# A change to a kernel

A Trainium2 kernel in raw Bass. Each change is traced through the code before it is run; then its result is given, and at the end why.

## The inputs

From the reference program:

~~~python
kernel_name = 'mk_dlrm_tower_d1_rec_r8_b34b01'
~~~

The reference program's inputs, by name, type and shape:

~~~text
r_dense_t: float32 [2048, 256]
ids: int32 [2048, 26]
tbl_0: float32 [1000, 64]
tbl_1: float32 [1000, 64]
tbl_2: float32 [1000, 64]
tbl_3: float32 [125000, 64]
tbl_4: float32 [12500, 64]
tbl_5: float32 [12500, 64]
tbl_6: float32 [12500, 64]
tbl_7: float32 [1000, 64]
tbl_8: float32 [12500, 64]
tbl_9: float32 [12500, 64]
tbl_10: float32 [1000, 64]
tbl_11: float32 [125000, 64]
tbl_12: float32 [125000, 64]
tbl_13: float32 [12500, 64]
tbl_14: float32 [12500, 64]
tbl_15: float32 [1000, 64]
tbl_16: float32 [1250, 64]
tbl_17: float32 [12500, 64]
tbl_18: float32 [1000, 64]
tbl_19: float32 [1000, 64]
tbl_20: float32 [1250, 64]
tbl_21: float32 [1000, 64]
tbl_22: float32 [1000, 64]
tbl_23: float32 [1250, 64]
tbl_24: float32 [1000, 64]
tbl_25: float32 [1250, 64]
W_top1: float32 [768, 512]
b_top1: float32 [512]
W_top2: float32 [512, 256]
b_top2: float32 [256]
W_top3: float32 [256, 1]
L0_rec_Wd: float32 [128, 256]
L0_rec_gd: float32 [128]
L0_rec_bd: float32 [128]
L0_rec_Ws: float32 [128, 64]
L0_rec_gs: float32 [128]
L0_rec_bs: float32 [128]
L0_rec_Wsi: float32 [32, 26]
L0_rec_gsi: float32 [32]
L0_rec_bsi: float32 [32]
L0_rec_Wl: float32 [512, 528]
L0_rec_gl: float32 [512]
L0_rec_bl: float32 [512]
~~~

## The kernel

This version passes the check below. Parts that the changes do not touch are left out, as marked.

~~~python
from contextlib import ExitStack
import numpy as np
import concourse.bass as bass
from concourse import mybir
F32 = mybir.dt.float32
F32R = mybir.dt.float32r
I32 = mybir.dt.int32
ALU = mybir.AluOpType
ACT = mybir.ActivationFunctionType
AX = mybir.AxisListType.X
EPS = 1e-5
VOCAB = [1000, 1000, 1000, 125000, 12500, 12500, 12500, 1000, 12500, 12500, 1000, 125000, 125000,
         12500, 12500, 1000, 1250, 12500, 1000, 1000, 1250, 1000, 1000, 1250, 1000, 1250]
B = 2048
NF = len(VOCAB)
D = 64
E = 128
NP = 32
DD = 256
ML = 512
USED = 384
H1, H2 = 512, 256
SQ = 4
GU = 8
SU = SQ * GU
UB = 4
SB = UB * SU
GB = UB * GU
NB = B // SB
NT = 13
PAIRS = (4, 3, 3, 3)
FIRST = (0, 4, 7, 10)
GN = 2 * NT
NG = NB * GN
HALF = SB // 2
SPAN = 6
UH = SU // 2
UNDER_WAY = 4
SLOTS = NP + 2
KC = 5
NK = 18
NKA = 11
ZROW = NP * SLOTS
PACK = 384
ZPAD = 3 + NP * (SLOTS + 1)
COL_SUM, COL_ONE, COL_ONES = 31, 63, 96
def pair_at(p, k):
    row, slot = divmod(p * SLOTS + 2 + p + k, SLOTS)
    if row >= NP or slot < 2 or slot - 2 == row:
        return None
    return max(row, slot - 2), min(row, slot - 2)
def interaction_rows():
    at = [pair_at(p, k + 1) for k in range(NK) for p in range(NP)]
    taken, rows = set(), []
    for pair in at:
        if pair is None or pair in taken:
            rows.append((-1, NP + 1, NP + 1))
# ... lines 58 to 63 left out
    assert len(taken) == NP * (NP - 1) // 2 and len(rows) == KC * 128
    return rows
def landings(j, one, batches):
    return 16 * len(range(one, 2 * PAIRS[j], UNDER_WAY)) * batches
def samples_of(t):
    return 128 * t // NF, (128 * t + 127) // NF
def parts_of_u(j):
    lo, hi = UH * j, UH * j + UH - 1
    parts = []
    for t in range(NT):
        first, last = samples_of(t)
        if first <= hi and last >= lo:
            parts.append((t, max(first, lo), min(last, hi)))
    assert parts[-1][0] < FIRST[j] + PAIRS[j]
    return parts
def dlrm_kernel(nc, a):
    scratch = nc.dram_tensor("products", (NB, 128, GB, SLOTS), F32, kind="Internal").ap()
    with ExitStack() as ctx:
        def sb(name, shape, dt=F32):
            return ctx.enter_context(nc.sbuf_tensor(name, shape, dt))
        def pb(name):
            return ctx.enter_context(nc.psum_tensor(name, [128, 512], F32))
        def sem(name):
            return ctx.enter_context(nc.semaphore(name))
# ... lines 88 to 133 left out
        index = sb("index", [128, NB, NT, 2], I32)
        rows = sb("rows", [128, UB, GU, D])
        et = sb("et", [128, GU // 2, 128])
        prod = sb("prod", [128, GU, D])
        var_e = sb("var_e", [128, GU])
        var_g = sb("var_g", [128, GU])
        sd_e = sb("sd_e", [128, GU])
        rs_e = sb("rs_e", [128, GU])
        rows_n = sb("rows_n", [128, NT, 2, D])
        ut_high = sb("ut_high", [128, UH * NP], F32R)
# ... lines 144 to 147 left out
        y_rs = sb("y_rs", [E, SU])
        feat = sb("feat", [E, UB, SU, SLOTS])
        zs = sb("zs", [128, 2, GU, SLOTS])
        dense_x = sb("dense_x", [128, DD])
        dt = sb("dt", [128, 2, 128])
        dt_all = sb("dt_all", [128, NB, 2, 128])
        x_stat = sb("x_stat", [128, 6])
        x_mv = sb("x_mv", [128, 2])
        x_sd = sb("x_sd", [128, 1])
        x_rs = sb("x_rs", [128, 1])
        x_hat = sb("x_hat", [128, E])
        x_g = sb("x_g", [128, E])
        x_full = sb("x_full", [128, E])
        zb = sb("zb", [128, ZPAD])
        zc = sb("zc", [128, KC * 128])
        zt_high = sb("zt_high", [128, KC, 128], F32R)
        zt_low = sb("zt_low", [128, KC, 128], F32R)
        l_stat = sb("l_stat", [128, 6])
        l_mv = sb("l_mv", [128, 2])
        l_sd = sb("l_sd", [128, 1])
        l_rs = sb("l_rs", [128, 1])
        z_hat = sb("z_hat", [128, USED])
        hz = sb("hz", [128, 3, 128])
        h1 = sb("h1", [128, 4, 128])
        h2 = sb("h2", [128, 2, 128])
        y_row = sb("y_row", [1, NB, SB])
        eps_col = sb("eps_col", [128, 1])
        p_t, p_q, p_u, p_z, p_a, p_b = (pb(n) for n in ("p_t", "p_q", "p_u", "p_z", "p_a", "p_b"))
        p_y = ctx.enter_context(nc.psum_tensor("p_y", [128, 1024], F32))
        skew = zb[:, 3:3 + NP * (SLOTS + 1)].rearrange("b (p k) -> b p k", k=SLOTS + 1)
        plain = zb[:, 0:ZROW].rearrange("b (p c) -> b p c", c=SLOTS)
        diagonals = skew.rearrange("b p k -> b k p")
        slot_first = plain.rearrange("b p c -> b c p")
        ids_first_in = sem("ids_first_in")
        ids_in = sem("ids_in")
        eye_in = sem("eye_in")
        base_in = sem("base_in")
        first_in = sem("first_in")
        wsi_in = sem("wsi_in")
        fold_in = sem("fold_in")
        w1z_in = sem("w1z_in")
        wl_in = sem("wl_in")
        x_weights_in = sem("x_weights_in")
        top_weights_in = sem("top_weights_in")
        nought_ready = sem("nought_ready")
        wc_done = sem("wc_done")
        wc_ready = sem("wc_ready")
        wy_done = sem("wy_done")
        wsi_ready = sem("wsi_ready")
        bs_picked = sem("bs_picked")
        c_picked = sem("c_picked")
        bias_chain = sem("bias_chain")
        bias_ready = sem("bias_ready")
        prepared = sem("prepared")
        units_ready = sem("units_ready")
        table_loaded = sem("table_loaded")
        bl_done = sem("bl_done")
        bl_ready = sem("bl_ready")
        fold_ready = sem("fold_ready")
        fold_done = sem("fold_done")
        wk_ready = sem("wk_ready")
        wk_summed = sem("wk_summed")
        wk_high_ready = sem("wk_high_ready")
        top_ready = sem("top_ready")
        gathered = [[sem(f"gathered{j}_{one}") for one in range(UNDER_WAY)] for j in range(UB)]
        index_ready = sem("index_ready")
        et_put = sem("et_put")
# ... lines 215 to 232 left out
        zs_ready = sem("zs_ready")
        z_stored = [sem(f"z_stored{m}") for m in range(2)]
        dense_x_in = sem("dense_x_in")
        dt_put = sem("dt_put")
        dt_ready = sem("dt_ready")
        x_done = sem("x_done")
        x_chain = sem("x_chain")
        x_var_ready = sem("x_var_ready")
        x_sd_ready = sem("x_sd_ready")
        x_ready = sem("x_ready")
        xt_done = sem("xt_done")
        xt_ready = sem("xt_ready")
        zb_in = [sem(f"zb_in{quarter}") for quarter in range(UB)]
        read_begun = sem("read_begun")
        sum_put = sem("sum_put")
        zc_ready = sem("zc_ready")
        zt_done = sem("zt_done")
        zt_ready = sem("zt_ready")
        zt_low_ready = sem("zt_low_ready")
        pack_done = sem("pack_done")
        pack_ready = sem("pack_ready")
        l_done = sem("l_done")
        l_stat_ready = sem("l_stat_ready")
        l_var_ready = sem("l_var_ready")
        l_sd_ready = sem("l_sd_ready")
        l_rs_ready = sem("l_rs_ready")
# ... lines 259 to 271 left out
        def after(eng, semaphore, count):
            if not isinstance(count, int) or count > 0:
                eng.wait_ge(semaphore, count)
        def stages(n):
            return n < NB, 1 <= n <= NB, 2 <= n
        def iterations(eng, body, peel=False):
            body(0, 0)
            body(1, 1)
            with eng.Fori(2, NB - 1 if peel else NB) as i:
                body(i, 2)
            if peel:
                body(NB - 1, NB - 1)
            body(NB, NB)
            body(NB + 1, NB + 1)
        def present(n, j):
            units, layer, _ = stages(n)
            return units, (layer if j < 1 else units), (layer if j < 2 else units)
        FOLD = ((0, 1, 2), (3, 4))
        assert [c for chunks in FOLD for c in chunks] == list(range(KC))
        N_FIRST, N_X, N_TOP = 5, 3, 5
        block = ctx.enter_context(nc.Block())
        @block.sync
        def _(sp):
# ... lines 295 to 298 left out
            sp.dma_start(gs_bs[:], a["gs_bs"]).then_inc(first_in, 16)
            sp.dma_start(row_pick[:], a["row_pick"]).then_inc(first_in, 16)
            sp.dma_start(row_mask[:], a["row_mask"]).then_inc(first_in, 16)
            sp.dma_start(eye[:], a["eye"]).then_inc(eye_in, 16)
            sp.dma_start(wsi[:], a["Wsi_rows"]).then_inc(wsi_in, 16)
            sp.dma_start(span_mask[:], a["span_mask"]).then_inc(wsi_in, 16)
            sp.dma_start(ids[:, 1:], a["ids"][:, 1:]).then_inc(ids_in, 16)
            dense = a["dense"].rearrange("(n b) d -> n b d", b=SB)
            def load_dense(i):
                sp.dma_start(dense_x[:], dense[i]).then_inc(dense_x_in, 16)
            def read_quarter(of, quarter, rows=range(SQ)):
                sp.sem_inc(read_begun, 1)
                for s in rows:
                    at = 32 * s + GU * quarter
                    sp.dma_start(plain[at:at + GU],
                                 scratch[of, 32 * s:32 * s + 32, GU * quarter:GU * quarter + GU, :].rearrange("p g c -> g p c")
                                 ).then_inc(zb_in[quarter], 16)
            def body(i, n):
                units, layer, top = stages(n)
                for j in range(UB):
                    if n == 0 and j == 3:
                        load_top()
                    if j == 2 and n < NB - 1:
                        sp.wait_ge(dt_put, i + 1)
                        load_dense(i + 1)
                    if present(n, j)[2]:
                        of, quarter = (i - 1 if j < 2 else i), (j - 2) % UB
                        if n < NB:
                            sp.wait_ge(zs_ready, UB * i + j - 1)
                            sp.dma_start(scratch[of, :, GU * quarter:GU * quarter + GU, :],
                                         zs[:, j % 2]).then_inc(z_stored[j % 2], 16)
                        if j < 2 and n < NB:
                            sp.wait_ge(z_stored[j % 2], 32 * i)
                            read_quarter(of, quarter)
                        if (n, j) == (NB, 1):
                            sp.wait_ge(z_stored[0], 32 * NB)
                            read_quarter(NB - 1, 2)
                            sp.wait_ge(z_stored[1], 32 * NB)
                            read_quarter(NB - 1, 3, range(2))
                        if j == 3:
                            if layer:
                                sp.wait_ge(zc_ready, 2 * i)
                                sp.sem_inc(read_begun, 1)
                            for m in range(2):
                                sp.wait_ge(z_stored[m], 32 * i + 16)
                                read_quarter(of, m)
            load_dense(0)
            sp.dma_start(wd[:], a["WdT"].rearrange("(c p) e -> p c e", p=128)).then_inc(x_weights_in, 16)
            sp.dma_start(gd_b[:], a["gd_rows"]).then_inc(x_weights_in, 16)
            sp.dma_start(bd_b[:], a["bd_rows"]).then_inc(x_weights_in, 16)
            sp.wait_ge(et_put, 1)
            sp.dma_start(w1z[:], a["W1"][0:USED, :].rearrange("(c p) m -> p c m", p=128)).then_inc(w1z_in, 16)
            sp.dma_start(gl_bl[:], a["gl_bl"]).then_inc(w1z_in, 16)
            sp.dma_start(pair_gb[:], a["pair_gb"]).then_inc(fold_in, 16)
            sp.dma_start(masks[:], a["masks"]).then_inc(fold_in, 16)
            sp.wait_ge(et_put, 2)
            sp.dma_start(wl[:], a["Wl_rows"].rearrange("(c p) m -> p c m", p=128)).then_inc(wl_in, 16)
            def load_top():
                sp.dma_start(b1[:], a["b1"]).then_inc(top_weights_in, 16)
                sp.dma_start(w1[:, 3:5, :], a["W1"][ML:ML + DD, :].rearrange("(c p) m -> p c m", p=128)
                             ).then_inc(top_weights_in, 16)
                sp.dma_start(w2[:], a["W2"].rearrange("(c p) m -> p c m", p=128)).then_inc(top_weights_in, 16)
                sp.dma_start(b2[:], a["b2"]).then_inc(top_weights_in, 16)
                sp.dma_start(w3[:], a["W3"]).then_inc(top_weights_in, 16)
# ... lines 363 to 368 left out
        def _(pool):
            for n in range(NB):
                for j in range(UB):
                    k = UB * n + j
                    if k < 2:
                        pool.wait_ge(index_ready, k + 1)
                    elif k == UB:
                        pool.wait_ge(index_ready, 3)
                    after(pool, rows_ready, k - UB + 1)
                    for g in range(2 * PAIRS[j]):
                        if g == 2:
                            after(pool, q_done, k - 1)
                        if g == 4:
                            after(pool, z_done, k - 3)
                        if g >= UNDER_WAY:
                            pool.wait_ge(gathered[j][g % UNDER_WAY], landings(j, g % UNDER_WAY, n) + 16 * (g // UNDER_WAY))
                        t = FIRST[j] + g // 2
                        pool.indirect_dma_start(
                            out=rows[:, j, g, :], out_offset=None, in_=a["table"],
                            in_offset=bass.IndirectOffsetOnAxis(ap=index[:, n, t, g % 2:g % 2 + 1], axis=0),
                        ).then_inc(gathered[j][g % UNDER_WAY], 16)
        @block.tensor
        def _(pe):
            def y_bank(n, h):
                return p_y[:, 512 * h:512 * h + 512] if n < NB else (p_t, p_q)[h][:]
            def hidden_1(n, m, chunks, out, start=True, stop=True):
                for c in chunks:
                    last = nc.tensor.matmul(out, w1[:, c, 128 * m:128 * m + 128],
                                            hz[:, c, :] if c < 3 else dt_all[:, n - 2, c - 3, :],
                                            start=start and c == chunks[0], stop=stop and c == chunks[-1])
                return last
            h1_banks = (p_t[:, 0:128], p_q[:, 0:128], p_z[:, 0:128], p_u[:, 0:128])
            def hidden_2(m, out):
                for c in range(4):
                    last = nc.tensor.matmul(out, w2[:, c, 128 * m:128 * m + 128], h1[:, c, :], start=c == 0, stop=c == 3)
                return last
            def turn_z_hat(i):
                pe.wait_ge(z_hat_ready, i - 1)
                for c in range(3):
                    last = nc.tensor.transpose(p_b[:, 128 * c:128 * c + 128], z_hat[:, 128 * c:128 * c + 128], eye[:])
                last.then_inc(hz_done, 1)
# ... lines 410 to 439 left out
            def body(i, n):
                units, layer, top = stages(n)
                for j in range(UB):
                    k = UB * i + j
                    now, lag1, lag2 = present(n, j)
                    if now:
                        for one in range(UNDER_WAY):
                            pe.wait_ge(gathered[j][one], landings(j, one, i + 1))
                        after(pe, et_ready, k)
                        for m in range(PAIRS[j]):
# ... lines 450 to 460 left out
                    if lag1:
# ... lines 462 to 464 left out
                        after(pe, ut_low_ready, k - 1)
                        of = (j - 1) % UB
                        parts = parts_of_u(of)
                        nc.tensor.matmul(p_u[:], nought[:, 0:128], nought[:], start=True, stop=False)
                        for at, (t, lo, hi) in enumerate(parts):
                            w = SPAN * t - samples_of(t)[0]
                            last = nc.tensor.matmul(
                                p_u[:, NP * (lo - UH * of):NP * (hi + 1 - UH * of)],
                                rows_n[:, t, :, :].rearrange("r h d -> r (h d)"),
                                wsi_c[:, w + lo:w + hi + 1, :].rearrange("r s p -> r (s p)"),
                                start=False, stop=at == len(parts) - 1)
                        last.then_inc(u_done, 1)
                    if now:
# ... lines 478 to 517 left out
                    if j == 3 and layer:
                        if n == 1:
                            pe.wait_ge(wk_summed, 1)
                        pe.wait_ge(zc_ready, 2 * i if n < NB else 2 * NB + 1)
                        if units:
                            pe.wait_ge(xt_ready, i + 1)
# ... lines 524 to 537 left out
                    if lag2:
                        pe.wait_ge(y_ready, UB * NB + 1 if (n, j) == (NB, 1) else k - 1)
                        pe.wait_ge(xt_ready, i if j < 2 else i + 1)
                        after(pe, zs_ready, k - 2)
                        for g in range(GU):
                            for s in range(SQ):
                                f = feat[:, (j - 2) % UB, GU * s + g, :]
                                last = nc.tensor.matmul(p_z[32 * s:32 * s + 32, SLOTS * g:SLOTS * g + SLOTS],
                                                        f[:, 2:SLOTS], f, start=True, stop=True)
                        last.then_inc(z_done, 1)
                    if n == 0 and j == 1:
# ... lines 549 to 607 left out
                    if j == 2 and n == NB + 1:
                        for c in range(4):
                            pe.wait_ge(h1_part_ready[c], 1)
                            for m, of in enumerate((p_y[:, 0:128], p_a[:, 128:256])):
                                last = nc.tensor.matmul(of, w2[:, c, 128 * m:128 * m + 128], h1[:, c, :],
                                                        start=c == 0, stop=c == 3)
                                if c == 3:
# ... lines 615 to 622 left out
        def _(act):
            def relu_1(m, of, signal=h1_ready):
                nc.scalar.activation(h1[:, m, :], of, ACT.Relu, bias=b1z[:, m:m + 1]).then_inc(signal, 1)
            def relu_2(m, of):
                nc.scalar.activation(h2[:, m, :], of[:, 128 * m:128 * m + 128], ACT.Relu, bias=b2[:, m:m + 1]).then_inc(h2_ready, 1)
            def put_out(i, of):
                nc.scalar.copy(y_row[:, i - 2, :], of[0:1, 256:384]).then_inc(out_ready, 1)
            act.wait_ge(units_ready, 1)
            nc.scalar.activation(x_sd[:], eps_col[:], ACT.Sqrt).then_inc(table_loaded, 1)
            act.wait_ge(table_loaded, 1)
            def body(i, n):
                units, layer, top = stages(n)
                for j in range(UB):
# ... lines 636 to 644 left out
                        after(act, out_done, i - 2)
                        relu_2(0, p_b)
                        relu_2(1, p_b)
                    if j == 0 and top and n < NB:
                        act.wait_ge(l_var_ready, i - 1)
                        nc.scalar.activation(l_sd[:], l_mv[:, 1:2], ACT.Sqrt, bias=eps_col[:]).then_inc(l_sd_ready, 1)
                    if lag1 and n < NB:
                        act.wait_ge(u_done, k)
                        after(act, y_done, k - 1)
                        nc.scalar.copy(ut_high[:], p_u[:]).then_inc(ut_high_ready, 1)
                    if j == 3 and layer:
                        for quarter in range(UB):
                            act.wait_ge(zb_in[quarter], 64 * i)
                        act.wait_ge(sum_put, i)
                        after(act, pack_done, i - 1)
                        upto = NK if n < NB else NKA
                        nc.scalar.copy(zc[:, 0:upto * NP].rearrange("b (k p) -> b k p", p=NP), diagonals[:, 0:upto, :]
                                       ).then_inc(zc_ready, 1)
                        if n < NB:
                            nc.scalar.copy(zc[:, NK * NP:].rearrange("b (k p) -> b k p", p=NP), slot_first[:, 0:2, :]
                                           ).then_inc(zc_ready, 1)
                    if j == 0 and units:
                        act.wait_ge(dt_put, i + 1)
                        after(act, x_done, i)
                        nc.scalar.copy(dt[:].rearrange("d c b -> d (c b)"), p_a[:, 0:DD]).then_inc(dt_ready, 1)
                        nc.scalar.copy(dt_all[:, i].rearrange("d c b -> d (c b)"), p_a[:, 0:DD]).then_inc(dt_ready, 1)
                    if j == 0 and top and n < NB:
                        act.wait_ge(hz_done, i - 1)
                        nc.scalar.copy(hz[:].rearrange("d c b -> d (c b)"), p_b[:, 0:USED]).then_inc(hz_ready, 1)
# ... lines 674 to 694 left out
                    if lag1:
                        act.wait_ge(y_done, k)
                        after(act, y_summed, k - 1)
                        if n < NB:
                            nc.scalar.activation(y_sq[:].rearrange("e b p -> e (b p)"), p_y[:], ACT.Square).then_inc(sq_ready, 1)
                        else:
                            for h, of in enumerate((p_t, p_q)):
                                nc.scalar.activation(y_sq[:, UH * h:UH * h + UH].rearrange("e b p -> e (b p)"), of[:], ACT.Square
                                                     ).then_inc(sq_ready, 1)
                    if j == 0 and n == NB:
                        act.wait_ge(y_summed, UB * NB + 1)
                        nc.scalar.activation(y_sd[:], y_sum[:], ACT.Sqrt, bias=eps_col[:], scale=1.0 / NP).then_inc(y_sd_ready, 1)
                    if lag2:
                        act.wait_ge(z_done, k - 1)
                        after(act, z_stored[j % 2], 16 * (2 * i + (j - 2) // 2))
                        nc.scalar.copy(zs[:, j % 2].rearrange("r g c -> r (g c)"), p_z[:, 0:GU * SLOTS]).then_inc(zs_ready, 1)
                    if lag2 and n == NB:
                        act.wait_ge(zs_ready, k - 1)
                        act.dma_start(scratch[NB - 1, :, GU * (2 + j):GU * (3 + j), :], zs[:, j]).then_inc(z_stored[j], 16)
                    if j == 3 and n == NB - 1:
                        act.wait_ge(u_done, UB * NB)
# ... lines 716 to 725 left out
                    if (n, j) in ((0, 3), (1, 1)):
                        if n == 1:
                            act.wait_ge(wk_summed, 1)
                        for c in range(KC - 1) if n == 0 else (KC - 1,):
                            act.wait_ge(wk_ready, c + 1)
                            nc.scalar.copy(wk_high[:, c, :], wk[:, c, :]).then_inc(wk_high_ready, 1)
                    if j == 1 and n == NB or j == 0 and n == NB + 1:
                        act.wait_ge(l_var_ready, i - 1)
                        nc.scalar.activation(l_sd[:], l_mv[:, 1:2], ACT.Sqrt, bias=eps_col[:]).then_inc(l_sd_ready, 1)
                        act.wait_ge(hz_done, i - 1)
                        nc.scalar.copy(hz[:].rearrange("d c b -> d (c b)"), p_b[:, 0:USED]).then_inc(hz_ready, 1)
                    if j == 1 and n == NB:
                        act.wait_ge(z_stored[1], 32 * NB)
                        for s in range(2, SQ):
                            at = 32 * s + GU * 3
                            act.dma_start(plain[at:at + GU],
                                          scratch[NB - 1, 32 * s:32 * s + 32, GU * 3:GU * UB, :].rearrange("p g c -> g p c")
                                          ).then_inc(zb_in[3], 16)
                    if j == 0 and n == NB + 1:
                        act.wait_ge(out_done, NB - 1)
                        put_out(NB, p_y[0:1, 512:])
                    if j == 2 and n == NB + 1:
                        act.wait_ge(h1_part_done, 1)
                        relu_1(0, p_t[:, 0:128], h1_part_ready[0])
                        act.wait_ge(h1_part_done, 3)
                        relu_1(2, p_z[:, 0:128], h1_part_ready[2])
                    if j == 3 and n == NB + 1:
                        act.wait_ge(h2_part_done, 1)
                        relu_2(0, p_y)
                        act.wait_ge(out_done, NB)
# ... lines 756 to 758 left out
        def _(dve):
# ... lines 760 to 763 left out
            nc.vector.tensor_tensor(index[:, 0, PAIRS[0]:, :], ids[:, 0, PAIRS[0]:, :], row_base[:, PAIRS[0]:, :], ALU.add
                                    ).then_inc(index_ready, 1)
            nc.vector.memset(eps_col[:], EPS).then_inc(prepared, 1)
            nc.vector.memset(gram[:], 0.0).then_inc(prepared, 1)
            nc.vector.memset(nought[:].bitcast(F32), 0.0).then_inc(nought_ready, 1)
            dve.wait_ge(wc_done, 1)
            nc.vector.tensor_copy(wc[:], p_b[:, 0:D]).then_inc(wc_ready, 1)
            nc.vector.tensor_scalar(wc_gs[:], p_b[:, 0:D].unsqueeze(1).to_broadcast([E, 2, D]), gs_bs[:, 0:1], None,
                                    ALU.mult).then_inc(wc_ready, 1)
            nc.vector.tensor_scalar(bs_pick[:], row_pick[:], gs_bs[:, 1:2], None, ALU.mult).then_inc(bs_picked, 1)
            nc.vector.memset(feat[:, :, :, 1], 1.0).then_inc(prepared, 1)
            nc.vector.memset(zb[:], 0.0).then_inc(prepared, 1)
            dve.wait_ge(wy_done, 1)
            nc.vector.tensor_copy(wy_high[:], p_t[:, 0:E]).then_inc(bias_chain, 1)
            for h in range(2):
                nc.vector.tensor_scalar(gram[D * h:D * h + D, D * h:D * h + D], p_q[D * h:D * h + D, 0:D], 1.0 / E,
                                        None, ALU.mult).then_inc(prepared, 1)
            dve.wait_ge(bias_chain, 1)
            nc.vector.tensor_tensor(wy_low[:], p_t[:, 0:E], wy_high[:].bitcast(F32), ALU.subtract).then_inc(prepared, 1)
            dve.wait_ge(wsi_in, 32)
            nc.vector.tensor_reduce(wsi_sum[:], wsi[:], AX, ALU.add).then_inc(prepared, 1)
            dve.wait_ge(prepared, 8)
            nc.vector.scalar_tensor_tensor(out=wsi_m[:], in0=wsi_sum[:].unsqueeze(2).to_broadcast([128, NT, NP]),
                                           scalar=-1.0 / NP, in1=wsi[:], op0=ALU.mult, op1=ALU.add).then_inc(prepared, 1)
            dve.wait_ge(prepared, 9)
            nc.vector.sem_inc(units_ready, 1)
            nc.vector.tensor_tensor(wsi_c[:].rearrange("r (t s) p -> r t s p", s=SPAN),
# ... lines 791 to 815 left out
            def prepare_fold():
                dve.wait_ge(fold_in, 32)
                for n, (u, v) in enumerate(((0, 1), (0, 3), (1, 2), (2, 3))):
                    nc.vector.tensor_tensor(pair_x[:, n, :], pair_gb[:, u, :], pair_gb[:, v, :], ALU.mult).then_inc(prepared, 1)
                dve.wait_ge(prepared, 13)
                for c in range(KC):
                    nc.vector.tensor_scalar(fold[:, c, :], masks[:, 0, c, :], pair_x[:, 1, c:c + 1], None, ALU.mult
                                            ).then_inc(prepared, 1)
                for m in (1, 2):
                    dve.wait_ge(prepared, 13 + KC * m)
                    for c in range(KC):
                        nc.vector.scalar_tensor_tensor(
                            out=fold[:, c, :], in0=masks[:, m, c, :], scalar=pair_x[:, m + 1, c:c + 1],
                            in1=fold[:, c, :], op0=ALU.mult, op1=ALU.add).then_inc(prepared, 1)
                dve.wait_ge(prepared, 28)
                nc.vector.sem_inc(fold_ready, 1)
                nc.vector.memset(skew[:, NP - 1:NP, 17], 1.0).then_inc(prepared, 1)
            def prepare_layers(part):
                if part == 0:
                    dve.wait_ge(bl_done, 1)
                    nc.vector.tensor_copy(bl_w1[:], p_b[:, 0:4]).then_inc(bl_ready, 1)
                    dve.wait_ge(w1z_in, 32)
                    for c in range(3):
                        nc.vector.tensor_scalar(w1[:, c, :], w1z[:, c, :], gl_bl[:, 0, c:c + 1], None, ALU.mult
                                                ).then_inc(prepared, 1)
                elif part == 1:
                    dve.wait_ge(wl_in, 16)
                    for c in range(KC):
                        nc.vector.tensor_scalar(wk[:, c, :], wl[:, c, :], pair_x[:, 0, c:c + 1], None, ALU.mult
                                                ).then_inc(wk_ready, 1)
                elif part == 2:
                    dve.wait_ge(fold_done, 1)
                    dve.wait_ge(wk_ready, KC)
                    nc.vector.tensor_tensor(wk[:, KC - 1, :], wk[:, KC - 1, :], p_b[:], ALU.add).then_inc(wk_summed, 1)
                    lower((0, 1))
                elif part == 3:
                    lower((2, 3))
                    dve.wait_ge(top_weights_in, 16 * N_TOP)
                    dve.wait_ge(bl_ready, 1)
                    nc.vector.tensor_tensor(b1z[:], bl_w1[:], b1[:], ALU.add).then_inc(prepared, 1)
                else:
                    lower((4,))
                    dve.wait_ge(prepared, 38)
                    nc.vector.sem_inc(top_ready, 1)
            def lower(chunks):
                for c in chunks:
                    dve.wait_ge(wk_high_ready, c + 1)
                    nc.vector.tensor_tensor(wk_low[:, c, :], wk[:, c, :], wk_high[:, c, :].bitcast(F32), ALU.subtract
                                            ).then_inc(prepared, 1)
            def relu_1(m, of, signal=h1_ready):
                nc.vector.tensor_scalar(h1[:, m, :], of, b1z[:, m:m + 1], 0.0, ALU.add, ALU.max).then_inc(signal, 1)
            def relu_2(m, of):
                nc.vector.tensor_scalar(h2[:, m, :], of[:, 128 * m:128 * m + 128], b2[:, m:m + 1], 0.0, ALU.add, ALU.max
                                        ).then_inc(h2_ready, 1)
            def normalize_layer(i):
                dve.wait_ge(l_done, i - 1)
                nc.vector.bn_stats(l_stat[:], p_b[:]).then_inc(l_stat_ready, 1)
                dve.wait_ge(top_weights_in, 16 * N_TOP)
                dve.wait_ge(l_stat_ready, i - 1)
                nc.vector.bn_aggr(l_mv[:], l_stat[:]).then_inc(l_var_ready, 1)
                dve.wait_ge(l_sd_ready, i - 1)
                nc.vector.reciprocal(l_rs[:], l_sd[:]).then_inc(l_rs_ready, 1)
                dve.wait_ge(l_rs_ready, i - 1)
                nc.vector.tensor_scalar(z_hat[:], p_b[:, 0:USED], l_mv[:, 0:1], l_rs[:], ALU.subtract, ALU.mult
                                ).then_inc(z_hat_ready, 1)
            def body(i, n):
                units, layer, top = stages(n)
                for j in range(UB):
# ... lines 884 to 914 left out
                        relu_2(0, p_y[:, 512:])
                        relu_2(1, p_y[:, 512:])
                    if j == 2 and n == NB + 1:
                        dve.wait_ge(h1_part_done, 2)
                        relu_1(1, p_q[:, 0:128], h1_part_ready[1])
                        dve.wait_ge(h1_part_done, 4)
                        relu_1(3, p_u[:, 0:128], h1_part_ready[3])
                    if j == 3 and n == NB + 1:
                        dve.wait_ge(h2_part_done, 2)
                        relu_2(1, p_a)
                    if j == 3 and n == NB:
                        for quarter in range(UB):
                            dve.wait_ge(zb_in[quarter], 64 * NB)
                        dve.wait_ge(pack_done, NB - 1)
                        nc.vector.tensor_copy(zc[:, NKA * NP:NK * NP].rearrange("b (k p) -> b k p", p=NP), diagonals[:, NKA:NK, :]
                                              ).then_inc(zc_ready, 1)
                        nc.vector.tensor_copy(zc[:, NK * NP:].rearrange("b (k p) -> b k p", p=NP), slot_first[:, 0:2, :]
                                              ).then_inc(zc_ready, 1)
                    if j == 3 and layer:
                        dve.wait_ge(pack_done, i)
                        after(dve, l_done, i - 1)
                        nc.vector.tensor_copy(zt_high[:, KC - 1, :], p_b[:, PACK:PACK + 128]).then_inc(pack_ready, 1)
                        dve.wait_ge(pack_ready, i)
                        nc.vector.tensor_tensor(zt_low[:, KC - 1, :], p_b[:, PACK:PACK + 128],
                                                zt_high[:, KC - 1, :].bitcast(F32), ALU.subtract).then_inc(zt_low_ready, 1)
                        dve.wait_ge(zt_ready, i)
                        nc.vector.tensor_tensor(zt_low[:, 0:KC - 1, :].rearrange("r c b -> r (c b)"), p_a[:],
                                                zt_high[:, 0:KC - 1, :].rearrange("r c b -> r (c b)").bitcast(F32),
                                                ALU.subtract).then_inc(zt_low_ready, 1)
                    if lag1:
                        if n < NB:
                            dve.wait_ge(sq_ready, k)
                            nc.vector.tensor_reduce(y_sum[:], y_sq[:], AX, ALU.add).then_inc(y_summed, 1)
                        else:
                            for h in range(2):
                                dve.wait_ge(sq_ready, UB * NB + h)
# ... lines 951 to 961 left out
                    if lag1:
# ... lines 963 to 966 left out
                        if n < NB:
                            nc.vector.tensor_tensor(feat[:, (j - 1) % UB, :, 2:SLOTS], p_y[:].rearrange("e (b p) -> e b p", p=NP),
                                                    y_rs[:].unsqueeze(2).to_broadcast([E, SU, NP]), ALU.mult).then_inc(y_ready, 1)
                        else:
                            for h, of in enumerate((p_t, p_q)):
                                nc.vector.tensor_tensor(feat[:, UB - 1, UH * h:UH * h + UH, 2:SLOTS],
                                                        of[:].rearrange("e (b p) -> e b p", p=NP),
                                                        y_rs[:, UH * h:UH * h + UH].unsqueeze(2).to_broadcast([E, UH, NP]),
                                                        ALU.mult).then_inc(y_ready, 1)
                    if j == 0 and units:
                        dve.wait_ge(x_sd_ready, i + 1)
                        nc.vector.reciprocal(x_rs[:], x_sd[:]).then_inc(x_chain, 1)
                        dve.wait_ge(x_chain, 4 * i + 2)
                        nc.vector.tensor_scalar(x_hat[:], p_a[:, 0:E], x_mv[:, 0:1], x_rs[:], ALU.subtract, ALU.mult
                                                ).then_inc(x_chain, 1)
                        dve.wait_ge(x_chain, 4 * i + 3)
                        nc.vector.tensor_tensor(x_g[:], x_hat[:], gd_b[:], ALU.mult).then_inc(x_chain, 1)
                        dve.wait_ge(x_chain, 4 * i + 4)
                        nc.vector.tensor_tensor(x_full[:], x_g[:], bd_b[:], ALU.add).then_inc(x_ready, 1)
                    if j == 3 and units:
                        after(dve, zc_ready, 2 * i)
                        nc.vector.tensor_reduce(skew[:, NP - 1:NP, 16], x_full[:], AX, ALU.add).then_inc(sum_put, 1)
                    if n == 0 and j == 1:
                        prepare_fold()
                    if n == 0 and 1 <= j < 3 or n == 1 and j == 0:
                        prepare_layers(j - 1 if n == 0 else 2)
                    if n == 1 and 1 <= j < 3:
                        prepare_layers(j + 2)
            iterations(dve, body, peel=True)
_TABLES = [f"tbl_{f}" for f in range(NF)]
def kernel(**inputs):
    import concourse.bacc as _bacc
    from concourse.bass_utils import run_bass_kernel_spmd as _run
    x = {k: np.asarray(v) for k, v in inputs.items()}
# ... lines 1001 to 1005 left out
    bsi = np.concatenate([x["L0_rec_bsi"], np.array([0.0, 0.0], np.float32)])
    at = np.arange(NT * 128)
    wsi_rows = x["L0_rec_Wsi"].T[at % NF].reshape(NT, 128, NP).transpose(1, 0, 2)
    nth = at // NF - np.repeat([samples_of(t)[0] for t in range(NT)], 128)
    span_mask = (nth[:, None] == np.arange(SPAN)).astype(np.float32).reshape(NT, 128, SPAN).transpose(1, 0, 2)
    ids = x["ids"].reshape(NB, 2, 2, UB, GU, NF).transpose(0, 1, 3, 2, 4, 5).reshape(NB, 2, NT, 128).transpose(3, 0, 2, 1)
    masks = np.zeros((3, KC * 128, 128), np.float32)
    for n, (col, p, q) in enumerate(pairs):
        if col < 0:
            continue
        if q < NP:
            masks[0, n, COL_ONES + p] = 1.0
            masks[1, n, COL_ONES + q] = 1.0
            masks[2, n, COL_ONE] = float(E)
        else:
            masks[1, n, COL_SUM] = 1.0
    row_pick = np.zeros((128, 2, D), np.float32)
# ... lines 1023 to 1026 left out
    def cols(v):
        return v.reshape(-1, 128).T
    arrays = {
        "ids": ids,
# ... lines 1031 to 1056 left out
    a = {k: nc.dram_tensor(f"in_{k}", v.shape, mybir.dt.from_np(v.dtype), kind="ExternalInput").ap()
         for k, v in arrays.items()}
    a["out"] = nc.dram_tensor("out_y", (B, 1), F32, kind="ExternalOutput").ap()
    dlrm_kernel(nc, a)
    r = _run(nc, [{f"in_{k}": v for k, v in arrays.items()}], core_ids=[0])
    return r.results[0]["out_y"]
~~~

## The check

Each version is built for the chip and then run in the instruction-level simulator with its race detector on. The run must end, and the outputs must be finite and agree with the reference within bounds. A version can fail by a data race, a semaphore race, a deadlock, NaN or inf, wrong values, a read of memory that it has not written, or a refusal by the build. The simulator fills memory that was never written with NaN and refuses most reads of bytes that still belong to an earlier tile.

## Change 1, to the kernel above

~~~diff
--- before.py
+++ after.py
@@ -159,6 +159,7 @@
         x_g = sb("x_g", [128, E])
         x_full = sb("x_full", [128, E])
         zb = sb("zb", [128, ZPAD])
+        zb_end = sb("zb_end", [128, ZPAD])
         zc = sb("zc", [128, KC * 128])
         zt_high = sb("zt_high", [128, KC, 128], F32R)
         zt_low = sb("zt_low", [128, KC, 128], F32R)
@@ -174,10 +175,11 @@
         eps_col = sb("eps_col", [128, 1])
         p_t, p_q, p_u, p_z, p_a, p_b = (pb(n) for n in ("p_t", "p_q", "p_u", "p_z", "p_a", "p_b"))
         p_y = ctx.enter_context(nc.psum_tensor("p_y", [128, 1024], F32))
-        skew = zb[:, 3:3 + NP * (SLOTS + 1)].rearrange("b (p k) -> b p k", k=SLOTS + 1)
-        plain = zb[:, 0:ZROW].rearrange("b (p c) -> b p c", c=SLOTS)
-        diagonals = skew.rearrange("b p k -> b k p")
-        slot_first = plain.rearrange("b p c -> b c p")
+        def views(buffer):
+            skew = buffer[:, 3:3 + NP * (SLOTS + 1)].rearrange("b (p k) -> b p k", k=SLOTS + 1)
+            plain = buffer[:, 0:ZROW].rearrange("b (p c) -> b p c", c=SLOTS)
+            return skew, plain, skew.rearrange("b p k -> b k p"), plain.rearrange("b p c -> b c p")
+        every_batch, last_batch = views(zb), views(zb_end)
         ids_first_in = sem("ids_first_in")
         ids_in = sem("ids_in")
         eye_in = sem("eye_in")
@@ -199,6 +201,7 @@
         bias_chain = sem("bias_chain")
         bias_ready = sem("bias_ready")
         prepared = sem("prepared")
+        zb_end_clear = sem("zb_end_clear")
         units_ready = sem("units_ready")
         table_loaded = sem("table_loaded")
         bl_done = sem("bl_done")
@@ -243,6 +246,7 @@
         xt_done = sem("xt_done")
         xt_ready = sem("xt_ready")
         zb_in = [sem(f"zb_in{quarter}") for quarter in range(UB)]
+        zb_end_in = [sem(f"zb_end_in{quarter}") for quarter in range(UB)]
         read_begun = sem("read_begun")
         sum_put = sem("sum_put")
         zc_ready = sem("zc_ready")
@@ -308,11 +312,14 @@
                 sp.dma_start(dense_x[:], dense[i]).then_inc(dense_x_in, 16)
             def read_quarter(of, quarter, rows=range(SQ)):
                 sp.sem_inc(read_begun, 1)
+                last = isinstance(of, int) and of == NB - 1
+                plain = (last_batch if last else every_batch)[1]
+                landed = (zb_end_in if last else zb_in)[quarter]
                 for s in rows:
                     at = 32 * s + GU * quarter
                     sp.dma_start(plain[at:at + GU],
                                  scratch[of, 32 * s:32 * s + 32, GU * quarter:GU * quarter + GU, :].rearrange("p g c -> g p c")
-                                 ).then_inc(zb_in[quarter], 16)
+                                 ).then_inc(landed, 16)
             def body(i, n):
                 units, layer, top = stages(n)
                 for j in range(UB):
@@ -321,6 +328,9 @@
                     if j == 2 and n < NB - 1:
                         sp.wait_ge(dt_put, i + 1)
                         load_dense(i + 1)
+                    if j == 3 and n == NB - 1:
+                        sp.wait_ge(z_stored[0], 32 * i + 16)
+                        read_quarter(i, 0)
                     if present(n, j)[2]:
                         of, quarter = (i - 1 if j < 2 else i), (j - 2) % UB
                         if n < NB:
@@ -335,13 +345,16 @@
                             read_quarter(NB - 1, 2)
                             sp.wait_ge(z_stored[1], 32 * NB)
                             read_quarter(NB - 1, 3, range(2))
-                        if j == 3:
+                        if j == 3 and n < NB - 1:
                             if layer:
                                 sp.wait_ge(zc_ready, 2 * i)
                                 sp.sem_inc(read_begun, 1)
                             for m in range(2):
                                 sp.wait_ge(z_stored[m], 32 * i + 16)
                                 read_quarter(of, m)
+                        if j == 3 and n == NB - 1:
+                            sp.wait_ge(z_stored[1], 32 * i + 16)
+                            read_quarter(of, 1)
             load_dense(0)
             sp.dma_start(wd[:], a["WdT"].rearrange("(c p) e -> p c e", p=128)).then_inc(x_weights_in, 16)
             sp.dma_start(gd_b[:], a["gd_rows"]).then_inc(x_weights_in, 16)
@@ -380,8 +393,6 @@
                             after(pool, q_done, k - 1)
                         if g == 4:
                             after(pool, z_done, k - 3)
-                        if g >= UNDER_WAY:
-                            pool.wait_ge(gathered[j][g % UNDER_WAY], landings(j, g % UNDER_WAY, n) + 16 * (g // UNDER_WAY))
                         t = FIRST[j] + g // 2
                         pool.indirect_dma_start(
                             out=rows[:, j, g, :], out_offset=None, in_=a["table"],
@@ -654,10 +665,11 @@
                         nc.scalar.copy(ut_high[:], p_u[:]).then_inc(ut_high_ready, 1)
                     if j == 3 and layer:
                         for quarter in range(UB):
-                            act.wait_ge(zb_in[quarter], 64 * i)
+                            act.wait_ge(*((zb_in[quarter], 64 * i) if n < NB else (zb_end_in[quarter], 64)))
                         act.wait_ge(sum_put, i)
                         after(act, pack_done, i - 1)
                         upto = NK if n < NB else NKA
+                        _, _, diagonals, slot_first = every_batch if n < NB else last_batch
                         nc.scalar.copy(zc[:, 0:upto * NP].rearrange("b (k p) -> b k p", p=NP), diagonals[:, 0:upto, :]
                                        ).then_inc(zc_ready, 1)
                         if n < NB:
@@ -738,9 +750,9 @@
                         act.wait_ge(z_stored[1], 32 * NB)
                         for s in range(2, SQ):
                             at = 32 * s + GU * 3
-                            act.dma_start(plain[at:at + GU],
+                            act.dma_start(last_batch[1][at:at + GU],
                                           scratch[NB - 1, 32 * s:32 * s + 32, GU * 3:GU * UB, :].rearrange("p g c -> g p c")
-                                          ).then_inc(zb_in[3], 16)
+                                          ).then_inc(zb_end_in[3], 16)
                     if j == 0 and n == NB + 1:
                         act.wait_ge(out_done, NB - 1)
                         put_out(NB, p_y[0:1, 512:])
@@ -829,7 +841,10 @@
                             in1=fold[:, c, :], op0=ALU.mult, op1=ALU.add).then_inc(prepared, 1)
                 dve.wait_ge(prepared, 28)
                 nc.vector.sem_inc(fold_ready, 1)
-                nc.vector.memset(skew[:, NP - 1:NP, 17], 1.0).then_inc(prepared, 1)
+                nc.vector.memset(every_batch[0][:, NP - 1:NP, 17], 1.0).then_inc(prepared, 1)
+                nc.vector.memset(zb_end[:], 0.0).then_inc(zb_end_clear, 1)
+                dve.wait_ge(zb_end_clear, 1)
+                nc.vector.memset(last_batch[0][:, NP - 1:NP, 17], 1.0).then_inc(zb_end_clear, 1)
             def prepare_layers(part):
                 if part == 0:
                     dve.wait_ge(bl_done, 1)
@@ -924,8 +939,9 @@
                         relu_2(1, p_a)
                     if j == 3 and n == NB:
                         for quarter in range(UB):
-                            dve.wait_ge(zb_in[quarter], 64 * NB)
+                            dve.wait_ge(zb_end_in[quarter], 64)
                         dve.wait_ge(pack_done, NB - 1)
+                        _, _, diagonals, slot_first = last_batch
                         nc.vector.tensor_copy(zc[:, NKA * NP:NK * NP].rearrange("b (k p) -> b k p", p=NP), diagonals[:, NKA:NK, :]
                                               ).then_inc(zc_ready, 1)
                         nc.vector.tensor_copy(zc[:, NK * NP:].rearrange("b (k p) -> b k p", p=NP), slot_first[:, 0:2, :]
@@ -985,6 +1001,7 @@
                         nc.vector.tensor_tensor(x_full[:], x_g[:], bd_b[:], ALU.add).then_inc(x_ready, 1)
                     if j == 3 and units:
                         after(dve, zc_ready, 2 * i)
+                        skew = (last_batch if n == NB - 1 else every_batch)[0]
                         nc.vector.tensor_reduce(skew[:, NP - 1:NP, 16], x_full[:], AX, ALU.add).then_inc(sum_put, 1)
                     if n == 0 and j == 1:
                         prepare_fold()
~~~

### Trace

Step 1. The hunks in order.
- `zb_end`, a [128, ZPAD] float32 SBUF buffer, is added.
- `skew`, `plain`, `diagonals` and `slot_first` become tuples `every_batch` (zb) and `last_batch` (zb_end).
- Semaphores `zb_end_clear` and four `zb_end_in` are added.
- `read_quarter` picks buffer and semaphore by `of`.
- SP at n = NB-1, j = 3 reads quarter 0 before storing quarter 1, reads quarter 1 afterwards, and drops its `zc_ready` wait and one `read_begun` increment.
- The pool loses its `gathered` wait for g >= 4.
- ACT waits and reads by buffer, and its two tail DMAs go to zb_end.
- DVE clears zb_end, puts a 1.0 at k = 17, waits on `zb_end_in`, reads `last_batch`, and writes the last sum to zb_end.

Step 2. Constants. SU = 32, SB = 128, NB = 16, SLOTS = 34. ZROW = 32*34 = 1088 and ZPAD = 3 + 32*35 = 1123. zb_end costs 4492 bytes per partition. The largest printed buffers are feat 17408, dt_all 16384, rows 8192 and y_row 8192 bytes. Some declarations are left out, so the total cannot be formed. The growth is small. Five more semaphores join the declared ones, against the 256 on the core according to the Trainium skill's overview, of which some are reserved.

Step 3. Does `n == NB - 1` ever occur on SP? `iterations` without peel would pass n = 2 up to i = 15. The SP call is left out. The unchanged `if j == 2 and n < NB - 1` calls `load_dense(i + 1)`, which would address dense[16] without a peel, so the passing code must peel SP. The DVE call shows `peel=True`. The changed ACT code tests only n < NB against n = NB, so it needs no peel.

Step 4. Which buffer does each batch use?
- In the Fori, i runs 2..14 and `of` is a register expression of at most 14, so `isinstance` gives False and zb is right.
- At i = 15, j = 0 and 1, `of` is 14, an int, so zb and `zb_in` are used.
- At j = 3, `of` is 15, so zb_end is used.
- At n = 16, j = 1, quarter 2 and half of quarter 3 go to zb_end, and ACT's rows 2 and 3 complete quarter 3.

Step 5. Counts. Quarters 0, 1 and 2 each get four DMAs, 64. Quarter 3 gets 2*16 from SP and 2*16 from ACT, 64. ACT and DVE wait for 64 on each, the full total. For zb, ACT at i = 15 waits 960 = 15 batches of 64, and batch 14 still adds to `zb_in`. At i = 16 no wait on `zb_in` remains.

Step 6. Is the early read of quarter 0 ordered after its store? The store at j = 2, i = 15 takes `z_stored[0]` to 496, and the new wait is 32*15+16 = 496. Could ACT's store of quarter 2 fill that count? Its zs copy at n = 16, j = 0 first waits 16*(32-1) = 496, so that increment comes later. The Trainium skill's DMA page says only the full increment means the data has landed, and this wait is for the full one. Quarter 1 waits 496 on `z_stored[1]` after its store. No cycle arises, because quarter 0's store is already issued.

Step 7. Is the lost `zc_ready` wait still needed? It kept SP from overwriting zb while ACT read batch 14. The destination is now zb_end, which nothing reads until n = 16, so the hazard is gone. `read_begun` ends one lower. No printed line waits on it. Parts of `body` are left out, so a hidden wait on its final count cannot be excluded.

Step 8. Who writes zb_end before the reads? The DVE memset runs in `prepare_fold` at n = 0, j = 1. `dve.wait_ge(zb_end_clear, 1)` orders the 1.0 after it. SP's first DMA at i = 15 follows `zs_ready`, fed by z_done and y_ready from much later DVE work, so the memset precedes it. The DMAs fill 0..1087 of every partition. The diagonals reach at most 3+31*35+17 = 1105, and 1088 onwards holds the zeros, the sum at 1104 and the 1.0 at 1105. No byte is unwritten.

Step 9. Nobody waits for the second increment of `zb_end_clear`. Is the 1.0 at k = 17 ordered before its reader? ACT at n = 16 reads only k 0..10, and DVE reads 11..17. Between lie fifteen batches in which DVE results are awaited by other engines and their answers awaited by DVE, such as `y_summed` to `y_sd_ready`. Later completions on that strict FIFO cover the memset. The sum at 1104 has `sum_put` = 16, awaited by ACT; DVE reads it after the n = 16 round trip through `y_summed`, `y_sd` and the final y. That closes both.

Step 10. The sum into zb_end at i = 15 waits `zc_ready` 30, which ACT's fifteen layer passes supply. `prepared` keeps its count, since the zb memset at k = 17 still increments it and the new ones do not, so the wait for 38 stands. PE's 2*16+1 = 33 is still ACT 31 plus DVE 2.

Step 11. The pool. For j = 0, g = 0 and g = 4 may now both be in flight on `gathered[0][0]`. Can one meet a wait meant for the other? PE waits `landings(0, 0, i+1)` = 32*(i+1), both transfers in full. For j = 1, semaphores 0 and 1 have two gathers and 2 and 3 have one, and the waits are 32 and 16 per batch. The DMA page's hazard of two DMAs sharing a semaphore needs an intermediate wait, and the printed ones were removed. Could the next batch add early? At k = 4 the pool waits `rows_ready` 1, which follows unit 0's processing and so PE's waits. The same wait guards overwriting rows[:, 0]. Destinations rows[:, j, g] are disjoint, and index slices per batch are not reused.

Step 12. Ring load without that wait: k = 0 gives 8 gathers, k = 1 gives 6, and k = 2 gives 2 before `q_done` 1, so 16 of 128 rows, 2048 row pairs. A 16 KiB by 16-partition ring of 16-byte entries holds 16384. There is room. `q_done` and `z_done` waits remain and form no new cycle.

Step 13. Names: `diagonals`, `slot_first` and `skew` are assigned inside the same branch before use, and `plain` is local to `read_quarter`. Operands are the same kinds of SBUF views as before.

Step 14. No fault follows from the printed lines. The riskiest new access is the second gather in flight on one semaphore, closed by PE's wait on the full `landings` sum and by `rows_ready`. Next comes the early quarter 0 read, closed by the wait for 496. The remaining doubt is left-out uses of `read_begun` or of the old view names. The forecast is that the version passes.

Verdict before the run: it passes the check (chance of passing: 86 in 100).

### Result

The version passed the check.

## Why change 1 passed

A near version failed with a semaphore race:

~~~text
SemaphoreRace: SP (I-284) increments semaphore 181:zb_in0 from 960 to 976 and is not ordered after Activation (I-3570)'s wait for it >= 960, which can be met by SP (I-228) (incremented it to 912), SP (I-233) (incremented it to 928), SP (I-238) (incremented it to 944), SP (I-243) (incremented it to 960) and also by SP (I-233) (incremented it to 928), SP (I-238) (incremented it to 944), SP (I-243) (incremented it to 960) and this update: on hardware the wait may pass after either.
~~~

From that version to this one (the hunks that bear on the fault; 2 others are left out):

~~~diff
--- before.py
+++ after.py
@@ -247,4 +247,5 @@
         xt_ready = sem("xt_ready")
         zb_in = [sem(f"zb_in{quarter}") for quarter in range(UB)]
+        zb_end_in = [sem(f"zb_end_in{quarter}") for quarter in range(UB)]
         read_begun = sem("read_begun")
         sum_put = sem("sum_put")
@@ -312,10 +313,12 @@
             def read_quarter(of, quarter, rows=range(SQ)):
                 sp.sem_inc(read_begun, 1)
-                plain = (last_batch if isinstance(of, int) and of == NB - 1 else every_batch)[1]
+                last = isinstance(of, int) and of == NB - 1
+                plain = (last_batch if last else every_batch)[1]
+                landed = (zb_end_in if last else zb_in)[quarter]
                 for s in rows:
                     at = 32 * s + GU * quarter
                     sp.dma_start(plain[at:at + GU],
                                  scratch[of, 32 * s:32 * s + 32, GU * quarter:GU * quarter + GU, :].rearrange("p g c -> g p c")
-                                 ).then_inc(zb_in[quarter], 16)
+                                 ).then_inc(landed, 16)
             def body(i, n):
                 units, layer, top = stages(n)
@@ -663,5 +666,5 @@
                     if j == 3 and layer:
                         for quarter in range(UB):
-                            act.wait_ge(zb_in[quarter], 64 * i)
+                            act.wait_ge(*((zb_in[quarter], 64 * i) if n < NB else (zb_end_in[quarter], 64)))
                         act.wait_ge(sum_put, i)
                         after(act, pack_done, i - 1)
@@ -750,5 +753,5 @@
                             act.dma_start(last_batch[1][at:at + GU],
                                           scratch[NB - 1, 32 * s:32 * s + 32, GU * 3:GU * UB, :].rearrange("p g c -> g p c")
-                                          ).then_inc(zb_in[3], 16)
+                                          ).then_inc(zb_end_in[3], 16)
                     if j == 0 and n == NB + 1:
                         act.wait_ge(out_done, NB - 1)
@@ -937,5 +940,5 @@
                     if j == 3 and n == NB:
                         for quarter in range(UB):
-                            dve.wait_ge(zb_in[quarter], 64 * NB)
+                            dve.wait_ge(zb_end_in[quarter], 64)
                         dve.wait_ge(pack_done, NB - 1)
                         _, _, diagonals, slot_first = last_batch
~~~

The easiest place to break is the completion count of quarter 0. Before the change, `sp.wait_ge(zc_ready, 2 * i)`, 30 at i = 15, held batch 15's reads until ACT had passed its waits on batch 14 and copied zb. Change 1 drops that wait at n = NB-1 and issues `read_quarter(i, 0)` early. A second buffer protects the bytes, but not the count.

The near version already used `last_batch`, yet its transfers still incremented `zb_in[quarter]`. Its message shows SP (I-284) taking zb_in0 from 960 to 976, unordered after Activation (I-3570)'s wait for 960. Three batch 14 updates plus this one could meet that wait, with one batch 14 read outstanding.

`landed = (zb_end_in if last else zb_in)[quarter]` removes this. zb_in0 now ends at 15 * 64 = 960, and each `zb_end_in` gets four increments of 16. ACT waits for 64 there at n = NB, as does DVE, and ACT's two tail DMAs increment `zb_end_in[3]`.

The rule comes from the message: no later increment may be able to stand in for one that a wait needs. The Trainium skill's DMA page states the same hazard for transfers in flight sharing a semaphore, and asks for one per in-flight slot. Harm on a chip from the near version: not run.

The trace in hindsight. The forecast was right. Step 5 carries it: "Quarters 0, 1 and 2 each get four DMAs, 64", and ACT's 960 is 15 * 64. Step 7 is incomplete: it credits the lost `zc_ready` wait only with keeping SP from overwriting zb. That wait also kept batch 15's increments behind ACT's wait for 960, and the trace never asks whether they could meet it. Step 6 asks this only of `z_stored`, and step 11 only of `gathered`. Step 14 therefore ranks the gathers as riskiest and omits the `zb_end_in` split. The pass settles, for the checker, the space left open in step 2 and the doubts about `read_begun` and old view names in steps 7 and 14. Step 3 inferred SP's unprinted peel. Step 12 assumed one descriptor pair per row.

To carry over. When a DMA is moved ahead of a wait because it now fills its own buffer, check also whether its increments can satisfy an older wait on the shared semaphore. Separate bytes do not separate counts.
